# A change to a kernel

A Trainium2 kernel in raw Bass. Each change is traced through the code before it is run; then its result is given, and at the end why.

## The inputs

From the reference program:

~~~python
kernel_name = 'mk_decoder_postln_d1_seqx_r8_44c269'
~~~

The reference program's inputs, by name, type and shape:

~~~text
x: float32 [32, 64, 256]
ctx_512: float32 [32, 64, 64]
L0_attn_Wq: float32 [192, 256]
L0_attn_Wk: float32 [192, 256]
L0_attn_Wv: float32 [384, 256]
L0_attn_Wa: float32 [6, 256]
L0_attn_Wb: float32 [6, 256]
L0_attn_A_log: float32 [6]
L0_attn_dt_bias: float32 [6]
L0_attn_conv_q_w: float32 [192, 1, 4]
L0_attn_conv_k_w: float32 [192, 1, 4]
L0_attn_conv_v_w: float32 [384, 1, 4]
L0_attn_Wg: float32 [384, 256]
L0_attn_norm_w: float32 [64]
L0_attn_Wo: float32 [256, 384]
L0_xattn_q_norm_w: float32 [256]
L0_xattn_k_norm_w: float32 [64]
L0_xattn_w_out: float32 [256, 256]
L0_ffn_wa: float32 [256, 16]
L0_ffn_rg: float32 [16, 256, 128]
L0_ffn_rgb: float32 [16, 128]
L0_ffn_rw1: float32 [16, 256, 128]
L0_ffn_rb1: float32 [16, 128]
L0_ffn_rw2: float32 [16, 128, 256]
L0_ffn_rb2: float32 [16, 256]
L0_ffn_sg: float32 [2, 256, 128]
L0_ffn_sgb: float32 [2, 128]
L0_ffn_sw1: float32 [2, 256, 128]
L0_ffn_sb1: float32 [2, 128]
L0_ffn_sw2: float32 [2, 128, 256]
L0_ffn_sb2: float32 [2, 256]
~~~

## The kernel

This version passes the check below. Parts that the changes do not touch are left out, as marked.

~~~python
from contextlib import ExitStack
import numpy as np
import concourse.bass as bass
from concourse import mybir
F32 = mybir.dt.float32
BF16 = mybir.dt.bfloat16
U32 = mybir.dt.uint32
ALU = mybir.AluOpType
ACT = mybir.ActivationFunctionType
AXX = mybir.AxisListType.X
B, T, D = 32, 64, 256
NTOK = B * T
P = 128
NT = NTOK // P
KD = D // P
H, DK, DV = 6, 32, 64
HH = H // 2
KR = HH * DK
# ... lines 19 to 24 left out
NCH = 7
# ... lines 26 to 35 left out
BL = 32
# ... lines 37 to 45 left out
C_KM = C_HM + HH
# ... lines 47 to 55 left out
def constants():
# ... lines 57 to 66 left out
    c[:, C_HSEL:C_HSEL + 32] = (p // DK == a) & (a < HH) & (p < KR)
    c[:, C_HM:C_HM + HH] = p // DK == np.arange(HH)[None, :]
# ... lines 69 to 88 left out
W_NORM = W_TAP + NCH * KSZ
# ... lines 90 to 101 left out
def build(nc, xt_d, x_d, ctx_d, consts_d, row_d, col_d, wc_d, wg_d, wo_d, wout_d, wa_d, wexp_d, bias_d, out_d):
    with ExitStack() as ctx:
# ... lines 104 to 115 left out
        scores_dr = nc.dram_tensor("scores_dr", [NT, P, H * T], F32, kind="Internal").ap()
# ... lines 117 to 120 left out
        inverse_dr = nc.dram_tensor("inverse_dr", [B, 2, BL, 2, HH * BL], F32, kind="Internal").ap()
# ... lines 122 to 128 left out
        xT = sb("xT", KD * NTOK)
        xn = sb("xn", NT * D)
        arena = sb("arena", 4 * NTOK)
# ... lines 132 to 153 left out
        xT3 = xT[:].rearrange("p (k n) -> p k n", k=KD)
# ... lines 155 to 162 left out
        T_G, T_C, T_NK, T_RQ, T_A, T_B = range(6)
        stats = small[:, 6 * NT * H:7 * NT * H]
        rq_tab = small[:, 7 * NT * H:7 * NT * H + NT]
        s_cst = dma_sem("weights_and_constants_in")
        s_wg = dma_sem("gate_weights_in")
        s_wo = dma_sem("out_weights_in")
        s_xt = [dma_sem(f"xt_in{g}") for g in range(NG)]
        s_xn = dma_sem("x_and_context_in")
        s_sc_out = [dma_sem(f"scores_out{u}") for u in range(2)]
        s_blk_in = dma_sem("blocks_in")
        s_inv_out = dma_sem("inverse_out")
        s_out = [dma_sem(f"out_done{u}") for u in range(2)]
        s_pair_in = [dma_sem(f"pair_in{b}") for b in range(2)]
        s_idb = counted("dve", "bf16_masks_ready")
        s_xs = counted("pool", "group_staged")
        s_gmm = counted("pe", "gate_projected")
        s_gev = counted("act", "gate_evacuated")
        s_proj = counted("pe", "channels_projected")
        s_tap0 = counted("act", "first_tap_done")
        s_tap = counted("dve", "taps_summed")
        s_conv = counted("dve", "convolved")
        s_silu = counted("act", "channels_activated")
        s_sq = counted("pool", "squares_ready")
        s_ss = counted("pe", "square_sums_ready")
        s_ssev = counted("act", "square_sums_evacuated")
        s_sst = counted("pe", "square_sums_turned")
        s_n2 = counted("dve", "square_sums_by_token")
        s_vtr = counted("pe", "values_turned")
        s_vev = counted("act", "values_by_token")
        s_gk = counted("act", "gating_act_step")
        s_gd = counted("dve", "gating_dve_step")
        s_pw = counted("pool", "pool_weight_step")
        xs = work[:, 0:KD * GT].rearrange("p (k n) -> p k n", k=KD)
        ybuf = work[:, 1024:1024 + 4 * GT].rearrange("p (j n) -> p j n", j=4)
        vs = work[:, 3072:3072 + 3 * GT].rearrange("p (j n) -> p j n", j=3)
        sqs = work[:, 4608:4608 + 4 * GT].rearrange("p (j n) -> p j n", j=4)
        ssb = work[:, 6656:6656 + GT]
        BANK = [0, 1, 2, 3, 0, 1, 2]
        taps = colp[:, W_TAP:W_TAP + NCH * KSZ].rearrange("p (j k) -> p j k", k=KSZ)
        def bank_free(j, g):
            return NCH * g + (j - 4 if j >= 4 else min(j + 4, 6 if j < 3 else 3) - NCH if j < 3 else 3 - NCH) + 1
        kst = work[:, 0:2 * 2 * P].rearrange("p (u f n) -> p u f n", u=2, f=2)
        blk = work[:, 512:512 + 2 * 2 * 2 * HH * P].rearrange("p (u f q h n) -> p u f q h n", u=2, f=2, q=2, h=HH)
        gst = work[:, 3584:3584 + 2 * H * T].rearrange("p (u h t) -> p u h t", u=2, h=H)
        est = work[:, 4352:4352 + 2 * H * T].rearrange("p (u h t) -> p u h t", u=2, h=H)
        rst = work[:, 5120:5120 + 2 * H * T].rearrange("p (u h t) -> p u h t", u=2, h=H)
        ast = work[:, 5888:5888 + 2 * H * T].rearrange("p (u h t) -> p u h t", u=2, h=H)
        s_kst = counted("act", "keys_staged")
        s_kblk = counted("pool", "key_blocks_ready")
        s_qblk = counted("dve", "query_blocks_ready")
        s_gst = counted("pool", "decays_spread")
        s_dmm = counted("pe", "decay_sums_ready")
        s_kmm = counted("pe", "products_ready")
        s_e = counted("act", "decay_factors_ready")
        s_ec = counted("dve", "weighted_factors_ready")
        s_rs = counted("dve", "system_ready")
        s_as = counted("dve", "attention_ready")
        rb = arena[:, 0:HH * BL * BL].rearrange("p (h i t) -> p h i t", h=HH, i=BL)
        nb_flat = arena[:, HH * BL * BL:2 * HH * BL * BL]
        nb = nb_flat.rearrange("p (i h t) -> p h i t", h=HH, i=BL)
        tmp_d = work[:, 7000:7000 + 2 * 256].rearrange("p (h n) -> p h n", h=2)
        tmp_p = work[:, 7512:7512 + 256].rearrange("p (h n) -> p h n", h=1)
        s_invd = counted("dve", "inversion_dve_step")
        s_invp = counted("pool", "inversion_pool_step")
        def invert(eng, sem, h0, nh, tmp):
            eng.memset(nb[:, h0:h0 + nh], 0.0).then_inc(sem, 1)
            eng.wait_ge(sem, at(1))
            for h in range(h0, h0 + nh):
                ins = eng.memset(nb_flat[:, h * BL:h * BL + (HH * BL + 1) * (BL - 1) + 1:HH * BL + 1], 1.0)
            ins.then_inc(sem, 1)
            for k, t in enumerate(range(BL - 1, 0, -1)):
                w = BL - t
                prod = tmp[:, 0:nh, 0:t * w].rearrange("p h (i c) -> p h i c", i=t)
                eng.wait_ge(sem, at(2 + 2 * k))
                eng.tensor_tensor(prod, over(rb[:, h0:h0 + nh, 0:t, t], 3, w), over(nb[:, h0:h0 + nh, t, t:BL], 2, t),
                                  ALU.mult).then_inc(sem, 1)
                eng.wait_ge(sem, at(3 + 2 * k))
                eng.tensor_tensor(nb[:, h0:h0 + nh, 0:t, t:BL], nb[:, h0:h0 + nh, 0:t, t:BL], prod,
                                  ALU.subtract).then_inc(sem, 1)
        at_s = xT[:, 0:1536].rearrange("p (b u h t) -> p b u h t", b=2, u=2, h=H)
        roff = xT[:, 1536:2304].rearrange("p (b u h t) -> p b u h t", b=2, u=2, h=H)
        n32 = xT[:, 2304:3072].rearrange("p (b u h t) -> p b u h t", b=2, u=2, h=H)
        vp = xT[:, 3072:3840].rearrange("p (u h t) -> p u h t", u=2, h=H)
        wsol = arena[:, 6144:6912].rearrange("p (u c) -> p u c", u=2)
        ysb = arena[:, 6912:7680].rearrange("p (u c) -> p u c", u=2)
        og = work[:, 7768:8536].rearrange("p (u c) -> p u c", u=2)
        osq = work[:, 8536:9304].rearrange("p (u c) -> p u c", u=2)
        ogT = work[:, 9304:10072].rearrange("p (u k n) -> p u k n", u=2, k=3)
        xr = work[:, 10072:10584].rearrange("p (u c) -> p u c", u=2)
        sgr = work[:, 10584:11352].rearrange("p (u c) -> p u c", u=2)
        ms = work[:, 11352:11364].rearrange("p (u c) -> p u c", u=2)
        rs = work[:, 11364:11376].rearrange("p (u c) -> p u c", u=2)
        bn = work[:, 11376:11388].rearrange("p (u c) -> p u c", u=2)
        mv = work[:, 11388:11392].rearrange("p (u c) -> p u c", u=2)
        sd = work[:, 11392:11394].rearrange("p (u c) -> p u c", u=2)
        rsd = work[:, 11394:11396].rearrange("p (u c) -> p u c", u=2)
        eps = work[:, 11396:11397]
        s_zero = counted("dve", "correction_banks_cleared")
        s_vp = counted("pool", "scaled_values_ready")
        s_sgr = counted("pool", "scaled_gate_ready")
        s_w0 = counted("pe", "block_solves_ready")
        s_w = counted("act", "block_solves_in_sbuf")
        s_y0 = counted("pe", "coupling_ready")
        s_y = counted("act", "coupling_in_sbuf")
        s_z = counted("pe", "correction_ready")
        s_w2 = counted("dve", "solution_ready")
        s_o = counted("pe", "attended_ready")
        s_og = counted("dve", "gated_ready")
        s_osq = counted("pool", "gated_squares_ready")
        s_ms = counted("dve", "gated_square_sums_ready")
        s_rms = counted("act", "gated_rms_ready")
        s_rr = counted("dve", "gated_scale_ready")
        s_og2 = counted("pool", "normed_ready")
        s_ot = counted("pe", "normed_turned")
# ... lines 277 to 284 left out
        kblk = arena[:, 0:4096].rearrange("p (u f h n) -> p u f h n", u=2, f=2, h=8)
        prob = arena[:, 4096:6144].rearrange("p (u f h k) -> p u f h k", u=2, f=2, h=8)
        probT = arena[:, 6144:8192].rearrange("p (u f c) -> p u f c", u=2, f=2)
# ... lines 288 to 344 left out
        hbuf = arena[:, 0:2 * GT].rearrange("p (u c) -> p u c", u=2)
        ybf = arena[:, 1024:1024 + 2 * GT].rearrange("p (u c) -> p u c", u=2)
        logitT = arena[0:E, 0:NTOK]
        wab = sb("wab", KD * E)
        brow2 = work[:, 4608:4608 + NE * D // 2].bitcast(BF16)
        def route(k):
            return arena[:, 3072 + k * NT * E:3072 + (k + 1) * NT * E].rearrange("p (n e) -> p n e", e=E)
        elog, aff, lower, pick, pick2, spare, chosen, cum, cum2, slot = (route(k) for k in range(10))
        elog_flat = arena[:, 3072:3072 + NT * E]
        best = arena[:, 5632:5632 + 8 * NT].rearrange("p (k n) -> p k n", k=8)
        w_flat = arena[:, 5632 + 5 * NT:5632 + 7 * NT]
        byexp = arena[:, 5760:5760 + 8 * E].rearrange("p (k e) -> p k e", k=8)
        by_tile = arena[:, 6468:6468 + NSLOT * E].rearrange("p (j e) -> p j e", e=E)
        expert_f = arena[:, 7236:7236 + NSLOT]
        bn3 = arena[:, 7284:7332].rearrange("p (b t c) -> p b t c", b=2, t=4)
        mv3 = arena[:, 7332:7348].rearrange("p (b t c) -> p b t c", b=2, t=4)
        sd3 = arena[:, 7348:7356].rearrange("p (b t) -> p b t", b=2)
        ri3 = arena[:, 7356:7364].rearrange("p (b t) -> p b t", b=2)
        ob = arena[:, 0:2 * 4 * D].rearrange("p (b c) -> p b c", b=2)
# ... lines 364 to 392 left out
        s_yh = counted("dve", "slot_product_ready")
        s_yt = counted("pe", "slot_product_turned")
        s_yte = counted("dve", "slot_product_turned_in_sbuf")
        s_yo = counted("pe", "slot_output_ready")
        s_yoe = counted("act", "slot_output_in_sbuf")
        s_f1 = counted("dve", "expert_rows_added")
        s_rw = dma_sem("router_weights_in")
        s_x2 = counted("dve", "second_layernorm_done")
        s_x2t = counted("pe", "tokens_turned")
        s_x2e = counted("act", "tokens_turned_in_sbuf")
        s_lg = counted("pe", "router_logits_by_expert_ready")
        s_lt = counted("act", "router_logits_by_expert_in_sbuf")
        s_lgt = counted("pe", "router_logits_turned")
        s_el = counted("act", "router_exponentials_ready")
        s_rt = counted("dve", "routing_step")
        s_h = counted("pe", "hidden_ready")
        s_ge = counted("act", "gate_branch_ready")
        s_yy = counted("dve", "hidden_product_ready")
        s_eot = counted("pe", "expert_output_tile_ready")
        s_ac = counted("dve", "expert_output_added")
        s_bn3 = counted("dve", "last_layernorm_stats_step")
        s_sd3 = counted("act", "last_layernorm_deviation_ready")
        s_ri3 = counted("dve", "last_layernorm_scale_ready")
        s_ob = counted("dve", "output_rows_ready")
        PIN = 4
        block = ctx.enter_context(nc.Block())
        @block.sync
        def _(sp):
            for v in range(W4):
                sp.sem_inc(s_yout[v], 16)
            for u in range(2):
                sp.sem_inc(s_out[u], 16)
                sp.sem_inc(s_sc_out[u], 16)
            sp.dma_start(xT3[:, :, 0:GT], xt_d.rearrange("(k p) n -> p k n", k=KD)[:, :, 0:GT]).then_inc(s_xt[0], 16)
            sp.dma_start(wg3, wg_d.rearrange("(k p) c -> p k c", k=KD)).then_inc(s_wg, 16)
            sp.dma_start(wc3, wc_d.rearrange("(k p) c -> p k c", k=KD)).then_inc(s_cst, 16)
            sp.dma_start(colp[:], col_d).then_inc(s_cst, 16)
            sp.dma_start(consts[:], consts_d).then_inc(s_cst, 16)
            sp.dma_start(rowp[:], row_d.partition_broadcast(P)).then_inc(s_cst, 16)
            for g in range(1, NG):
                sp.dma_start(xT3[:, :, g * GT:(g + 1) * GT],
                             xt_d.rearrange("(k p) n -> p k n", k=KD)[:, :, g * GT:(g + 1) * GT]).then_inc(s_xt[g], 16)
            sp.dma_start(wo3, wo_d.rearrange("(k p) c -> p k c", k=3)).then_inc(s_wo, 16)
            sp.dma_start(wout3, wout_d.rearrange("(k p) c -> p k c", k=KD)).then_inc(s_wo, 16)
            sp.dma_start(x3, x_d.rearrange("(n p) d -> p n d", p=P)).then_inc(s_xn, 16)
            sp.dma_start(ctxn[:].rearrange("p (n c) -> p n c", c=CKV),
                         ctx_d.rearrange("(n p) c -> p n c", p=P)).then_inc(s_xn, 16)
            sp.dma_start(bsp[:, 0:BPC], bias_d).then_inc(s_brow, 16)
            sp.wait_ge(s_bs, at(1))
            sp.wait_ge(s_xn, 32)
            for j in range(0, NSLOT + 2, 2):
                sp.dma_start(slots_dr[j * P:(j + 2) * P].rearrange("(t p) d -> p t d", p=P), over(zero[:], 1, 2)
                             ).then_inc(s_zero_in, 16)
            sp.wait_ge(s_bs, at(6))
# ... lines 447 to 453 stand in the diff
                    sp.dma_start(scores_dr[bass.ds(n, 1)].rearrange("n p c -> p (n c)"),
                                 rst[:, u].rearrange("p h t -> p (h t)")).then_inc(s_sc_out[u], 16)
# ... lines 456 to 469 stand in the diff
                for f in range(2):
                    p0 = 64 * r + 32 * f
                    sp.dma_start(inverse_dr[:, r, :, f, :], nb_flat[p0:p0 + 32].rearrange("p (i c) -> p i c", i=BL)
                                 ).then_inc(s_inv_out, 16)
            sp.wait_ge(s_inv_out, 16 * 4)
            with sp.Fori(0, NT // 4) as k:
                for b in range(2):
                    i = 2 * k + b
                    sp.wait_ge(s_o, at(2 * (i - 1)))
                    sp.dma_start(at_s[:, b].rearrange("p u h t -> p u (h t)"),
                                 attend_dr[bass.ds(2 * i, 2)].rearrange("n p c -> p n c")).then_inc(s_pair_in[b], 16)
                    for u in range(2):
                        sp.dma_start(roff[:, b, u], scores_dr[bass.ds(2 * i + u, 1)].rearrange(
                            "n p (h q t) -> (n p) h q t", h=H, q=2)[:, :, 1]).then_inc(s_pair_in[b], 16)
                    sp.dma_start(n32[:, b].rearrange("p u h t -> p u (h t)"),
                                 inverse_dr[bass.ds(4 * i, 4)].rearrange("(n s) r i f c -> (s r i) n (f c)", s=2)
                                 ).then_inc(s_pair_in[b], 16)
            with sp.Fori(0, NT // 2) as i:
                for u in range(2):
                    n = 2 * i + u
                    sp.wait_ge(s_vb, at(n - 1))
                    sp.wait_ge(s_invp, at(64))
                    for z in range(2):
                        sp.dma_start(vdup[64 * z:64 * z + 64, u],
                                     ctx_d.rearrange("(n s k) c -> n k s c", s=2, k=T)[bass.ds(n, 1)]
                                     .rearrange("n k s c -> (n k) s c")).then_inc(s_vin[u], 16)
            sp.wait_ge(s_og, at(NT))
            sp.wait_ge(s_rsd, at(NT))
            for e in range(0, E, 4):
                sp.dma_start(wres[:, e * EW:(e + 4) * EW].rearrange("p (e c) -> p e c", e=4),
                             wexp_d[e:e + 4].rearrange("e p c -> p e c")).then_inc(s_wr, 16)
            sp.dma_start(wsh, wexp_d[E:NE].rearrange("e p c -> p e c")).then_inc(s_rw, 16)
            sp.dma_start(wab[:].rearrange("p (k e) -> p k e", k=KD),
                         wa_d.rearrange("(k p) e -> p k e", k=KD)).then_inc(s_rw, 16)
            sp.dma_start(brow2[0:3, :], bias_dr[:, E * 2 * F:]).then_inc(s_rw, 16)
            for b in range(2):
                sp.wait_ge(s_scat[b], 16 + 16 * NT)
            def load_rows(i):
                for v in range(W4):
                    sp.wait_ge(s_xgt, at(W4 * (i - 1) + v + 1))
                    sp.dma_start(xg[:, v, :], slots_dr[bass.ds((W4 * i + v) * P, P)]).then_inc(s_xg[v], 16)
            def store_rows(i):
                for v in range(W4):
                    j = W4 * i + v
                    sp.wait_ge(s_yoe, at(j + 1))
                    sp.dma_start(expert_dr[bass.ds(j * P, P)], yob[:, v, :]).then_inc(s_yout[v], 16)
            load_rows(0)
            load_rows(1)
            with sp.Fori(0, NSLOT // W4 - 2) as i:
                load_rows(i + 2)
                store_rows(i)
            store_rows(NSLOT // W4 - 2)
            store_rows(NSLOT // W4 - 1)
            with sp.Fori(0, NT // 8) as i:
# ... lines 524 to 533 left out
        def _(pe):
# ... lines 535 to 553 left out
            def sum_and_turn(g):
# ... lines 555 to 562 left out
                for j in range(3):
                    pe.wait_ge(s_silu, at(NCH * g + 5 + j))
# ... lines 565 to 584 left out
            project_channels(0, range(NCH))
# ... lines 586 to 588 left out
            with pe.Fori(0, NG - 2) as i:
                project_channels(i + 1, range(4))
                sum_and_turn(i)
                project_channels(i + 1, range(4, NCH))
# ... lines 593 to 595 left out
            project_channels(NG - 1, range(4, NCH))
# ... lines 597 to 599 left out
            pe.wait_ge(s_conv, at(NCH * NG))
            pe.wait_ge(s_idb, at(3))
            alone(pe)
            with pe.Fori(0, NT // 2) as i:
                for u in range(2):
# ... lines 605 to 617 left out
                    for f in range(2):
                        for s in range(2):
                            mm = pe.matmul(ps[64 * s:64 * s + 64, 2 + 2 * u + f, 0:2 * HH * T],
# ... lines 621 to 708 left out
            with pe.Fori(0, NT // 4 - 1) as k:
# ... lines 710 to 783 left out
            with pe.Fori(0, NT // 2 - 2) as i:
# ... lines 785 to 889 left out
                    alone(pe)
                    pe.transpose(ps[:, 2 * v + 1, 0:P], yhb[:, v, :], ident).then_inc(s_yt, 1)
            def outputs(i, which, last=False):
                for v in range(W4):
                    j = W4 * i + v
                    e = which[v]
                    pe.wait_ge(s_yte, at(j + 1))
                    if not last:
                        pe.wait_ge(s_xge, at(j + W4 + 1))
                    alone(pe)
                    o = ps[:, 2 * v, 0:D]
                    pe.matmul(o, onesb[0:3, :], brow2[0:3, bass.ds(e * D, D)], start=True, stop=False)
                    pe.matmul(o, yTb[:, v, :], wres[:, bass.ds(e * EW + 2 * KD * F, D)],
                              start=False, stop=True).then_inc(s_yo, 1)
            turn_rows(0)
            with pe.Fori(0, NSLOT // W4 - 1) as i:
                which = hidden(i)
                turn_rows(i + 1)
                turn_products(i)
                outputs(i, which)
            which = hidden(NSLOT // W4 - 1)
            turn_products(NSLOT // W4 - 1)
            outputs(NSLOT // W4 - 1, which, last=True)
        @block.scalar
        def _(act):
            start_counts(act, "act")
            act.wait_ge(s_cst, 64)
            def keep_gates(g):
                for m in range(SPG):
                    n = SPG * g + m
                    act.wait_ge(s_gmm, at(n + 1))
                    act.activation(sg[:, bass.ds(n * HV, HV)], ps[:, 4 + m % 2, 0:HV], ACT.Silu)
                    act.activation(ab[:, bass.ds(n * 2 * H, 2 * H)], ps[:, 4 + m % 2, HV:NGATE],
                                   ACT.Copy).then_inc(s_gev, 1)
            def first_tap(g, j):
                act.wait_ge(s_proj, at(NCH * g + j + 1))
                act.wait_ge(s_silu, at(bank_free(j, g)))
                act.activation(ybuf[0:ROWS[j], BANK[j], :], ps[0:ROWS[j], BANK[j], :], ACT.Copy,
                               scale=taps[0:ROWS[j], j, KSZ - 1:KSZ]).then_inc(s_tap0, 1)
            def silu(g, j):
                act.wait_ge(s_conv, at(NCH * g + j + 1))
                if j < 4:
                    dst = arena[0:KR, bass.ds(g * GT + j * NTOK, GT)]
                else:
                    dst = vs[:, j - 4, :]
                    act.wait_ge(s_vtr, at(3 * (g - 1) + j - 3))
                act.activation(dst, ybuf[0:ROWS[j], BANK[j], :], ACT.Silu).then_inc(s_silu, 1)
            def keep_sums_values(g):
                act.wait_ge(s_ss, at(g + 1))
                act.wait_ge(s_sst, at(g))
                act.activation(ssb, ps[:, 7, :], ACT.Copy).then_inc(s_ssev, 1)
                for j in range(3):
                    act.wait_ge(s_vtr, at(3 * g + j + 1))
                    act.activation(
# ... lines 944 to 958 stand in the diff
            keep_gates(1)
            with act.Fori(0, NG - 2) as i:
                first_channels(i + 1)
                keep_sums_values(i)
                last_channels(i + 1)
                keep_gates(i + 2)
            first_channels(NG - 1)
            keep_sums_values(NG - 2)
            last_channels(NG - 1)
            keep_sums_values(NG - 1)
            a_t, b_t = tab(T_A), tab(T_B)
            act.wait_ge(s_gd, at(2))
            act.activation(a_t, a_t, ACT.Exp, scale=-1.0).then_inc(s_gk, 1)
            act.activation(b_t, ab3[:, :, H:2 * H], ACT.Exp, scale=-1.0).then_inc(s_gk, 1)
            act.activation(rowp[:, R_ALOG:R_ALOG + H], rowp[:, R_ALOG:R_ALOG + H], ACT.Exp).then_inc(s_gk, 1)
            act.wait_ge(s_gk, at(1))
            act.activation(a_t, a_t, ACT.Ln, bias=1.0).then_inc(s_gk, 1)
            act.wait_ge(s_gd, at(5))
            act.activation(tab(T_NK).rearrange("p (n h) -> p n h", h=H), n23[:, :, H:2 * H],
                           ACT.Sqrt).then_inc(s_gk, 1)
            act.activation(tab(T_RQ).rearrange("p (n h) -> p n h", h=H), n23[:, :, 0:H],
                           ACT.Sqrt, scale=float(DK)).then_inc(s_gk, 1)
            with act.Fori(0, NT // 2) as i:
                for u in range(2):
                    n = 2 * i + u
                    act.wait_ge(s_kmm, at(n - 1))
                    for f in range(2):
                        ins = act.activation(kst[0:KR, u, f, :], arena[0:KR, bass.ds(n * P + (2 + f) * NTOK, P)], ACT.Copy)
                    ins.then_inc(s_kst, 1)
                    act.wait_ge(s_dmm, at(n + 1))
                    act.wait_ge(s_as, at(n - 1))
                    act.activation(est[:, u].rearrange("p h t -> p (h t)"), ps[:, u, 0:H * T], ACT.Exp).then_inc(s_e, 1)
            act.wait_ge(s_zero, at(2))
            act.wait_ge(s_kd, at(2))
            act.activation(rk, rk, ACT.Sqrt, bias=eps, scale=1.0 / CKV).then_inc(s_ka, 1)
            act.wait_ge(s_zero, at(3))
            def keep_solves(i):
                for u in range(2):
                    n = 2 * i + u
                    act.wait_ge(s_w0, at(n + 1))
                    act.wait_ge(s_o, at(n - 1))
                    act.activation(wsol[:, u, :], ps[:, u, 0:HV], ACT.Copy).then_inc(s_w, 1)
            def keep_coupling(i):
                for u in range(2):
                    n = 2 * i + u
                    act.wait_ge(s_y0, at(n + 1))
                    act.wait_ge(s_z, at(n - 1))
                    act.activation(ysb[:, u, :], ps[:, 2 + u, 0:HV], ACT.Copy).then_inc(s_y, 1)
            def head_roots(i):
                for u in range(2):
                    n = 2 * i + u
                    act.wait_ge(s_ms, at(n + 1))
                    act.activation(ms[:, u, :], ms[:, u, :], ACT.Sqrt, bias=eps, scale=1.0 / DV).then_inc(s_rms, 1)
            def keep_heads(i):
# ... lines 1013 to 1025 left out
            with act.Fori(0, NT // 2 - 1) as i:
# ... lines 1027 to 1078 left out
            with act.Fori(0, NT // 2 - 2) as i:
# ... lines 1080 to 1139 left out
            with act.Fori(0, NSLOT // W4 - 1) as i:
# ... lines 1141 to 1145 left out
            with act.Fori(0, NT // 8) as i:
# ... lines 1147 to 1152 left out
        def _(dve):
# ... lines 1154 to 1167 left out
            def convolve(g, tiles):
                for j in tiles:
                    m = NCH * g + j
# ... lines 1171 to 1180 left out
            def keep_sums(g):
                dve.wait_ge(s_sst, at(g + 1))
                for f in range(2):
                    ins = dve.tensor_copy(
                        n2[:, bass.ds(SPG * 2 * H * g, SPG * 2 * H)].rearrange(
                            "p (m q f h) -> p m q f h", m=SPG, q=2, f=2)[:, :, :, f, :],
                        ps[:, 6, :].rearrange("p (m q f c) -> p m q f c", m=SPG, q=2, f=2)[:, :, :, f, 0:HH])
                ins.then_inc(s_n2, 1)
            convolve(0, range(NCH))
            with dve.Fori(0, NG - 1) as i:
                convolve(i + 1, range(4))
                keep_sums(i)
                convolve(i + 1, range(4, NCH))
# ... lines 1194 to 1200 left out
            dve.scalar_tensor_tensor(a_t, g_t, -1.0, g_t, ALU.mult, ALU.max).then_inc(s_gd, 1)
            dve.wait_ge(s_gd, at(2))
            dve.tensor_scalar(g_t, g_t, 0.0, None, ALU.max).then_inc(s_gd, 1)
            dve.wait_ge(s_n2, at(NG))
            dve.tensor_scalar(n2[:], n2[:], 1e-6, None, ALU.add).then_inc(s_gd, 1)
            dve.wait_ge(s_gd, at(4))
            dve.tensor_copy(c_t.rearrange("p (n h) -> p n h", h=H), n23[:, :, H:2 * H]).then_inc(s_gd, 1)
            dve.wait_ge(s_gk, at(4))
            dve.tensor_tensor(g_t, g_t, a_t, ALU.add).then_inc(s_gd, 1)
            dve.wait_ge(s_gd, at(6))
            dve.scalar_tensor_tensor(g_t, g_t, -1.0, over(rowp[:, R_ALOG:R_ALOG + H], 1, NT),
                                     ALU.mult, ALU.mult).then_inc(s_gd, 1)
            dve.scalar_tensor_tensor(c_t, b_t, 1.0, c_t, ALU.add, ALU.mult).then_inc(s_gd, 1)
            dve.wait_ge(s_gd, at(8))
            dve.reciprocal(c_t, c_t).then_inc(s_gd, 1)
            dve.wait_ge(s_gk, at(6))
            dve.reciprocal(tab(T_RQ), tab(T_RQ)).then_inc(s_gd, 1)
            dve.wait_ge(s_gd, at(9))
            def query_blocks(n, u):
                dve.wait_ge(s_kmm, at(n - 1))
                for f in range(2):
                    ins = dve.tensor_tensor(blk[0:KR, u, f, 1], over(arena[0:KR, bass.ds(n * P + f * NTOK, P)], 1, HH),
                                            over(consts[0:KR, C_HM:C_HM + HH], 2, P), ALU.mult)
                ins.then_inc(s_qblk, 1)
            def matrices(i, u):
                n = 2 * i + u
                dve.wait_ge(s_e, at(n + 1))
                dve.tensor_tensor(est[:, u], est[:, u], over(small[:, bass.ds(n * H + T_C * NT * H, H)], 2, T),
                                  ALU.mult).then_inc(s_ec, 1)
                dve.wait_ge(s_ec, at(n + 1))
                dve.wait_ge(s_kmm, at(n + 1))
                prod = ps[:, 2 + 2 * u:4 + 2 * u, 0:2 * HH * T].rearrange("p f (q c) -> p f q c", q=2)
                e2 = est[:, u].rearrange("p (f h) t -> p f (h t)", f=2)
                dve.wait_ge(s_sc_out[u], 32 * i + 16)
                dve.tensor_tensor(rst[:, u].rearrange("p (f h) t -> p f (h t)", f=2), prod[:, :, 0], e2,
                                  ALU.mult).then_inc(s_rs, 1)
                dve.tensor_tensor(ast[:, u].rearrange("p (f h) t -> p f (h t)", f=2), prod[:, :, 1], e2,
                                  ALU.mult).then_inc(s_as, 1)
            query_blocks(0, 0)
            with dve.Fori(0, NT // 2 - 1) as i:
                for u in range(2):
                    query_blocks(2 * i + u + 1, 1 - u)
                    matrices(i, u)
            query_blocks(NT - 1, 1)
            matrices(NT // 2 - 1, 0)
            matrices(NT // 2 - 1, 1)
            dve.wait_ge(s_xn, 32)
            dve.memset(eps, 1e-5).then_inc(s_zero, 1)
            dve.memset(eps16, HD * 1e-5).then_inc(s_zero, 1)
            dve.tensor_tensor(ksq, ctxn[:], ctxn[:], ALU.mult).then_inc(s_kd, 1)
            dve.wait_ge(s_kd, at(1))
            dve.tensor_reduce(rk, ksq.rearrange("p (n c) -> p n c", c=CKV), AXX, ALU.add).then_inc(s_kd, 1)
            dve.wait_ge(s_ka, at(1))
# ... lines 1254 to 1260 stand in the diff
            dve.wait_ge(s_xn, 32)
            def finish_solution(i):
                for u in range(2):
                    n = 2 * i + u
                    dve.wait_ge(s_z, at(n + 1))
                    dve.tensor_tensor(wsol[:, u, :], wsol[:, u, :], ps[:, 4 + u, 0:HV], ALU.subtract).then_inc(s_w2, 1)
            def gate_values(i):
                for u in range(2):
                    n = 2 * i + u
                    dve.wait_ge(s_o, at(n + 1))
                    dve.wait_ge(s_sgr, at(n + 1))
                    dve.wait_ge(s_ot, at(n - 1))
                    dve.tensor_tensor(og[:, u, :], ps[:, 6 + u, 0:HV], sgr[:, u, :], ALU.mult).then_inc(s_og, 1)
            def head_squares(i):
                for u in range(2):
                    n = 2 * i + u
                    dve.wait_ge(s_osq, at(n + 1))
                    dve.wait_ge(s_rr, at(n - 1))
                    dve.tensor_reduce(ms[:, u, :], osq[:, u, :].rearrange("p (h t) -> p h t", h=H), AXX,
                                      ALU.add).then_inc(s_ms, 1)
            def head_scales(i):
                for u in range(2):
                    n = 2 * i + u
                    dve.wait_ge(s_rms, at(n + 1))
                    dve.wait_ge(s_og2, at(n - 1))
                    dve.reciprocal(rs[:, u, :], ms[:, u, :]).then_inc(s_rr, 1)
            def add_residual(i):
                for u in range(2):
                    n = 2 * i + u
                    dve.wait_ge(s_xo, at(n + 1))
                    dve.wait_ge(s_x1, at(n - 1))
                    dve.tensor_tensor(xr[:, u, :], ps[:, u, 0:D], xn[:, bass.ds(n * D, D)], ALU.add).then_inc(s_xr, 1)
            def row_moments(i):
                for u in range(2):
                    n = 2 * i + u
                    dve.wait_ge(s_xr, at(n + 1))
                    dve.wait_ge(s_sd, at(n - 1))
                    dve.bn_stats(bn[:, u, :], xr[:, u, :]).then_inc(s_bn, 1)
                    dve.wait_ge(s_bn, at(2 * n + 1))
                    alone(dve)
                    dve.bn_aggr(mv[:, u, :], bn[:, u, :]).then_inc(s_bn, 1)
            def norm_rows(i):
                for u in range(2):
                    n = 2 * i + u
                    dve.wait_ge(s_sd, at(n + 1))
                    dve.reciprocal(rsd[:, u, :], sd[:, u, :]).then_inc(s_rsd, 1)
                    dve.wait_ge(s_rsd, at(n + 1))
                    dve.tensor_scalar(xn[:, bass.ds(n * D, D)], xr[:, u, :], mv[:, u, 0:1], rsd[:, u, :],
                                      ALU.subtract, ALU.mult).then_inc(s_x1, 1)
                    dve.scalar_tensor_tensor(rq_tab[:, bass.ds(n, 1)], mv[:, u, 1:2], rsd[:, u, :], rsd[:, u, :],
                                             ALU.mult, ALU.mult).then_inc(s_rq, 1)
            finish_solution(0)
            gate_values(0)
            head_squares(0)
            head_scales(0)
            with dve.Fori(0, NT // 2 - 1) as i:
# ... lines 1317 to 1367 left out
            with dve.Fori(0, NT // 2 - 1) as i:
# ... lines 1369 to 1465 left out
            with dve.Fori(0, NSLOT // W4) as i:
# ... lines 1467 to 1500 left out
            with dve.Fori(0, NT // 8) as i:
# ... lines 1502 to 1506 left out
        def _(pool):
            start_counts(pool, "pool")
            def stage_group(g):
                pool.wait_ge(s_gmm, at(SPG * g))
                pool.tensor_copy(xs, xT3[:, :, bass.ds(g * GT, GT)]).then_inc(s_xs, 1)
            def square_channels(g):
                for j in range(4):
                    pool.wait_ge(s_silu, at(NCH * g + j + 1))
                    pool.wait_ge(s_ss, at(g))
                    src = arena[0:KR, bass.ds(g * GT + j * NTOK, GT)]
                    pool.tensor_tensor(sqs[0:KR, j, :], src, src, ALU.mult).then_inc(s_sq, 1)
            pool.wait_ge(s_xt[0], 16)
            stage_group(0)
            for g in range(1, NG):
                pool.wait_ge(s_xt[g], 16)
            with pool.Fori(0, NG - 1) as i:
                stage_group(i + 1)
                square_channels(i)
            square_channels(NG - 1)
            pool.wait_ge(s_cst, 64)
            pool.wait_ge(s_wo, 32)
            pool.tensor_scalar(wo[:], wo[:], colp[:, W_NORM:W_NORM + 1], None, ALU.mult).then_inc(s_pw, 1)
            pool.wait_ge(s_bs, at(1))
            for b in range(2):
                pool.dma_start(slots_dr[(NSLOT + 2 + b) * P:(NSLOT + 3 + b) * P], zero[:]).then_inc(s_scat[b], 16)
            pool.wait_ge(s_gd, at(9))
            pool.wait_ge(s_ss, at(NG))
            with pool.Fori(0, NT // 2) as i:
                for u in range(2):
                    n = 2 * i + u
                    pool.wait_ge(s_dmm, at(n - 1))
                    pool.tensor_tensor(gst[:, u], over(small[:, bass.ds(n * H + T_G * NT * H, H)], 2, T),
                                       over(tmask, 1, H), ALU.mult).then_inc(s_gst, 1)
                    pool.wait_ge(s_kmm, at(n - 1))
                    for f in range(2):
                        ins = pool.tensor_tensor(blk[0:KR, u, f, 0],
                                                 over(arena[0:KR, bass.ds(n * P + (2 + f) * NTOK, P)], 1, HH),
                                                 over(consts[0:KR, C_HM:C_HM + HH], 2, P), ALU.mult)
                    ins.then_inc(s_kblk, 1)
            def turned(ins):
                ins.then_inc(s_kp, 1)
            for w0, nh, (cosw, sinw) in ((R_QN, NH, rope_q), (R_KN, NKV, rope_k)):
                w = rowp[:, w0:w0 + nh * HD]
                turned(pool.tensor_tensor(cosw.rearrange("p (h c) -> p h c", h=nh), w.rearrange("p (h c) -> p h c", h=nh),
                                          over(consts[:, C_COS:C_COS + HD], 1, nh), ALU.mult))
                for z in range(2):
                    turned(pool.tensor_tensor(sinw.rearrange(halves, h=nh, z=2)[:, :, z],
                                              w.rearrange(halves, h=nh, z=2)[:, :, 1 - z],
                                              over(consts[:, C_SIN + 8 * z:C_SIN + 8 * z + 8], 1, nh), ALU.mult))
            pool.wait_ge(s_kp, at(6))
            pool.wait_ge(s_kd, at(4))
            turned(pool.tensor_tensor(kt1.rearrange("p (n c) -> p n c", c=CKV), ctx3, over(rope_k[0], 1, NT), ALU.mult))
            for h in range(NKV):
                for z in range(2):
                    a, b = HD * h + 8 * z, HD * h + 8 * (1 - z)
                    turned(pool.tensor_tensor(kt2.rearrange("p (n c) -> p n c", c=CKV)[:, :, a:a + 8], ctx3[:, :, b:b + 8],
# ... lines 1563 to 1569 stand in the diff
                    n = 2 * i + u
                    pool.wait_ge(s_w0, at(n - 1))
                    pool.tensor_tensor(vp[:, u], vt[:, bass.ds(n * HV, HV)].rearrange("p (h t) -> p h t", h=H),
                                       over(small[:, bass.ds(n * H + T_NK * NT * H, H)], 2, DV), ALU.mult).then_inc(s_vp, 1)
            def scale_gate(i):
                for u in range(2):
                    n = 2 * i + u
                    pool.wait_ge(s_og, at(n - 1))
                    pool.tensor_tensor(sgr[:, u, :].rearrange("p (h t) -> p h t", h=H),
                                       sg[:, bass.ds(n * HV, HV)].rearrange("p (h t) -> p h t", h=H),
                                       over(small[:, bass.ds(n * H + T_RQ * NT * H, H)], 2, DV), ALU.mult).then_inc(s_sgr, 1)
            def square_heads(i):
                for u in range(2):
                    n = 2 * i + u
                    pool.wait_ge(s_og, at(n + 1))
                    pool.wait_ge(s_ms, at(n - 1))
                    pool.tensor_tensor(osq[:, u, :], og[:, u, :], og[:, u, :], ALU.mult).then_inc(s_osq, 1)
            def norm_heads(i):
                for u in range(2):
                    n = 2 * i + u
                    pool.wait_ge(s_rr, at(n + 1))
                    o3 = og[:, u, :].rearrange("p (h t) -> p h t", h=H)
                    pool.wait_ge(s_osq, at(n + 1))
                    pool.tensor_tensor(o3, o3, over(rs[:, u, :], 2, DV), ALU.mult).then_inc(s_og2, 1)
            scale_values(0)
            scale_gate(0)
            with pool.Fori(0, NT // 2 - 1) as i:
                scale_values(i + 1)
                square_heads(i)
                norm_heads(i)
                scale_gate(i + 1)
            square_heads(NT // 2 - 1)
            norm_heads(NT // 2 - 1)
            pool.wait_ge(s_kp, at(16))
            def rotate_queries(i):
                for u in range(2):
                    n = 2 * i + u
                    pool.wait_ge(s_kqt, at(n - 1))
                    pool.wait_ge(s_x1, at(n + 1))
                    row = xn[:, bass.ds(n * D, D)]
                    pool.tensor_tensor(qt1[:, u, :], row, rope_q[0], ALU.mult)
                    for z in range(2):
                        ins = pool.tensor_tensor(qt2[:, u, :].rearrange(halves, h=NH, z=2)[:, :, z],
                                                 row.rearrange(halves, h=NH, z=2)[:, :, 1 - z],
                                                 rope_q[1].rearrange(halves, h=NH, z=2)[:, :, z], ALU.mult)
                        ins.then_inc(s_qr, 1)
                    pool.wait_ge(s_qr, at(3 * n + 2))
                    pool.tensor_tensor(qr[:, u, :], qt1[:, u, :], qt2[:, u, :], ALU.add).then_inc(s_qr, 1)
            def block_keys(i):
                for u in range(2):
                    n = 2 * i + u
                    pool.wait_ge(s_kqe, at(n + 1))
                    pool.wait_ge(s_sc, at(2 * (n - 1)))
                    for f in range(2):
# ... lines 1624 to 1639 left out
            with pool.Fori(0, NT // 2 - 1) as i:
# ... lines 1641 to 1646 left out
            with pool.Fori(0, NT // 8) as i:
# ... lines 1648 to 1660 left out
            with pool.Fori(0, NT // 8) as i:
# ... lines 1662 to 1672 left out
def kernel(**inputs):
# ... lines 1674 to 1682 left out
    for j in range(NCH):
# ... lines 1684 to 1710 left out
    return r.results[0]["out_dram"].reshape(B, T, D)
~~~

## The check

Each version is built for the chip and then run in the instruction-level simulator with its race detector on. The run must end, and the outputs must be finite and agree with the reference within bounds. A version can fail by a data race, a semaphore race, a deadlock, NaN or inf, wrong values, a read of memory that it has not written, or a refusal by the build. The simulator fills memory that was never written with NaN and refuses most reads of bytes that still belong to an earlier tile.

## Change 1, to the kernel above

~~~diff
--- before.py
+++ after.py
@@ -447,7 +447,8 @@
             sp.dma_start(bias_dr.rearrange("k (p c) -> p k c", p=P), bsb[:].rearrange("p (k c) -> p k c", k=3)).then_inc(s_brow, 16)
             sp.wait_ge(s_brow, 32)
             sp.dma_start(brow[0:3, :], bias_dr[:, 0:E * 2 * F]).then_inc(s_brow, 16)
-            with sp.Fori(0, NT // 2) as i:
+            rows = scores_dr.rearrange("n (s r i) (f h q t) -> r f q (n s) h i t", s=2, r=2, f=2, h=HH, q=2)
+            def store_matrices(i):
                 for u in range(2):
                     n = 2 * i + u
                     sp.wait_ge(s_rs, at(n + 1))
@@ -456,14 +457,21 @@
                     sp.wait_ge(s_as, at(n + 1))
                     sp.dma_start(attend_dr[bass.ds(n, 1)].rearrange("n p c -> p (n c)"),
                                  ast[:, u].rearrange("p h t -> p (h t)")).then_inc(s_sc_out[u], 16)
-            for u in range(2):
-                sp.wait_ge(s_sc_out[u], 32 * (NT // 2) + 16)
-            rows = scores_dr.rearrange("n (s r i) (f h q t) -> r f q (n s) h i t", s=2, r=2, f=2, h=HH, q=2)
-            for r in range(2):
-                for f in range(2):
-                    p0 = 64 * r + 32 * f
-                    for h in range(HH):
-                        sp.dma_start(rb[p0:p0 + 32, h], rows[r, f, r, :, h]).then_inc(s_blk_in, 16)
+            def load_blocks(b0, b1):
+                for u in range(2):
+                    sp.wait_ge(s_sc_out[u], b1 // 2 * 16 + 16)
+                for r in range(2):
+                    for f in range(2):
+                        p0 = 64 * r + 32 * f
+                        for h in range(HH):
+                            sp.dma_start(rb[p0 + b0:p0 + b1, h], rows[r, f, r, b0:b1, h]).then_inc(s_blk_in, 16)
+            CUT = 3 * NT // 8
+            with sp.Fori(0, CUT) as i:
+                store_matrices(i)
+            load_blocks(0, 4 * CUT)
+            with sp.Fori(0, NT // 2 - CUT) as i:
+                store_matrices(i + CUT)
+            load_blocks(4 * CUT, B)
             sp.wait_ge(s_invd, at(64))
             sp.wait_ge(s_invp, at(64))
             for r in range(2):
@@ -944,15 +952,14 @@
                         vt[:, bass.ds(SPG * HV * g, SPG * HV)].rearrange("p (m c) -> p m c", m=SPG)[:, :, j * P:(j + 1) * P],
                         ps[:, 6, :].rearrange("p (m c) -> p m c", m=SPG), ACT.Copy).then_inc(s_vev, 1)
             def first_channels(g):
-                first_tap(g, 0)
-                for j in range(1, 4):
+                for j in range(4):
                     first_tap(g, j)
-                    silu(g, j - 1)
             def last_channels(g):
                 for j in range(4, NCH):
+                    silu(g, j - 4)
                     first_tap(g, j)
-                    silu(g, j - 1)
-                silu(g, NCH - 1)
+                for j in range(NCH - 4, NCH):
+                    silu(g, j)
             keep_gates(0)
             first_channels(0)
             last_channels(0)
@@ -1254,7 +1261,7 @@
             dve.reciprocal(rk, rk).then_inc(s_kd, 1)
             dve.wait_ge(s_kd, at(3))
             dve.tensor_tensor(ctx3, ctx3, over(rk, 2, CKV), ALU.mult).then_inc(s_kd, 1)
-            dve.wait_ge(s_blk_in, 16 * 12)
+            dve.wait_ge(s_blk_in, 2 * 16 * 12)
             invert(dve, s_invd, 0, 2, tmp_d)
             dve.wait_ge(s_as, at(NT))
             dve.memset(ps[:, 4:6, :], 0.0).then_inc(s_zero, 1)
@@ -1563,7 +1570,7 @@
                                               over(rope_k[1][:, a:a + 8], 1, NT), ALU.mult))
             pool.wait_ge(s_kp, at(15))
             turned(pool.tensor_tensor(krope[:], kt1, kt2, ALU.add))
-            pool.wait_ge(s_blk_in, 16 * 12)
+            pool.wait_ge(s_blk_in, 2 * 16 * 12)
             invert(pool, s_invp, 2, 1, tmp_p)
             def scale_values(i):
                 for u in range(2):
~~~

### Trace

1. The hunks in order.
 - Hunk 1 (sync): the store loop body becomes `store_matrices(i)`. It touches `scores_dr`, `attend_dr`, `rst`, `ast`, `s_rs`, `s_as` and `s_sc_out`. `rows` moves up.
 - Hunk 2 (sync): the loop is split at `CUT = 3 * NT // 8`. `load_blocks(b0, b1)` loads `rb` (arena columns) in two parts and increments `s_blk_in`.
 - Hunk 3 (scalar): `first_channels` and `last_channels` reorder `first_tap` and `silu`. They touch `ybuf`, PSUM banks 0 to 3, `s_tap0` and `s_silu`.
 - Hunks 4 and 5: DVE and pool wait for `2 * 16 * 12` on `s_blk_in`.

2. Constants. NTOK = 32·64 = 2048, P = 128, NT = 16, H = 6, HH = 3, KR = 96, BL = 32. `ybuf` spans 1024 to 3072 with 4·GT, which fits GT = 512. CUT = 48 // 8 = 6.

3. Store loop counts. The first trips run i = 0..5, n = 0..11; the second run `i + CUT` = 6, 7, n = 12..15. Each trip adds 32 to `s_sc_out[u]`, over an initial 16 from `sp.sem_inc(s_sc_out[u], 16)`. After trip 0 it is 48, after trip 5 it is 208, after trip 7 it is 272. `load_blocks(0, 24)` waits for 24 // 2 · 16 + 16 = 208, and `load_blocks(24, 32)` waits for 272. Both equal the total of everything issued to date, so no later DMA can fill the count early, as the Trainium skill's DMA page warns for shared semaphores. The DVE wait `32 * i + 16` is unchanged and still matches. This closes.

4. DRAM side of the loads. `rows` has (n s) as its batch axis, b = 2n + s. Batches 0..23 are tiles n = 0..11, exactly the tiles stored by trips 0..5. Batches 24..31 are n = 12..15. The source of each load was therefore written before its wait passes. Shapes: `rb[p0 + b0:p0 + b1, h]` is [24, 32, 32] and then [8, 32, 32], matching `rows[r, f, r, b0:b1, h]`. Partitions start at p0 in {0, 32, 64, 96}, and the second part at p0 + 24; all lie within 128, and DMA moves them. Closed.

5. `s_blk_in` count. Each `load_blocks` issues 2·2·3 = 12 DMAs; two calls issue 24, that is 384 = 2·16·12. Both consumers wait for 384. Closed. It also means `invert` starts after all loads, so its clearing of `nb` comes late enough.

6. SBUF side of the early load. Which bytes does `rb` occupy, and does anyone still need them? `rb = arena[:, 0:HH * BL * BL]` is columns 0..3071: h = 0 takes 0..1023, h = 1 takes 1024..2047, h = 2 takes 2048..3071. The same arena holds the activated channels, written by `dst = arena[0:KR, bass.ds(g * GT + j * NTOK, GT)]`: j = 0 in 0..2047, j = 1 in 2048..4095, j = 2 and 3 from 4096.

7. Who reads those channels. `query_blocks(n, u)` reads `arena[0:KR, bass.ds(n * P + f * NTOK, P)]` for f = 0, 1.
 - Tile 0, f = 0: columns 0..127, and the read is long done by trip 6.
 - Tile 12, f = 0: 1536..1663. Tile 13: 1664..1791. Tile 14: 1792..1919. Tile 15: 1920..2047. All lie inside `rb` h = 1.
 - f = 1 for these tiles begins at 3584, beyond `rb`.
 - The key reads on scalar and pool use `(2 + f) * NTOK`, from 4096, also beyond it.
 In partitions, the read covers 0..95, while the first load writes 0..23, 32..55, 64..87 and 96..119. The overlap is real for tiles 12 to 15, f = 0.

8. Is every such read done before the first load? The DVE loop calls `query_blocks(2 * i + u + 1, 1 - u)` before `matrices(i, u)`. At i = 5, u = 1 it reads tile 12, then runs `matrices` for n = 11. The load waits on the stores of n = 11, which wait on `s_rs` and `s_as` at 12. So the tile 12 read is ordered before the load; only that one closes.

9. Tile 13 is read at i = 6, u = 0, after `matrices(5, 1)`. Its wait is `dve.wait_ge(s_kmm, at(n - 1))`, n = 13, so 12 products. Tile 14 is read at i = 6, u = 1, with 13 products. Tile 15 is read after the loop, with 14. None of these waits names `s_blk_in`. In the other direction, the load's gate is `s_sc_out[0]` and `s_sc_out[1]` at 208, which needs nothing from DVE past n = 11. So the DMA write to columns 1024..2047 and the DVE reads of tiles 13 to 15 have no ordering in either direction.

10. Could an indirect path order them? `matrices(6, u)` waits for `s_sc_out[u]` at 32·6 + 16 = 208, the same value the load awaits, so it says only that the stores landed. `matrices(7, u)` waits for 240, which needs the stores of trip 6. Sync issues those after the 12 load DMAs, but `matrices(7, u)` comes on DVE after the reads of tiles 13 to 15, so its wait is too late to order them. In any case an order of load before read would replace the query values with system blocks. In the old code the single load waited for the total after the last trip, so every `query_blocks` had finished. That protection is gone.

11. Scalar reorder. `first_tap(g, j)` for j = 4..6 waits `bank_free` = 7g + j − 3, met by `silu(g, j - 4)` issued just before it. For j = 0..2 the wait is 7(g−1) + j + 5, and for j = 3 it is 7(g−1) + 4, all from the previous group. For g = 1: 5, 6, 7 and 4, all within the seven silus of group 0. The order on `s_silu` and on `s_tap0` stays 0..6. `silu` for j = 4..6 waits `s_vtr` up to 3(g−1) + j − 3, which PE supplies in `sum_and_turn(g - 1)`.

12. Could the reorder deadlock? PE's `sum_and_turn(i)` needs the previous group's `s_silu`, and scalar's `keep_sums_values(i)` comes before `last_channels(i + 1)`, so group i's sums wait on nothing from group i + 1's silus in the printed lines. Part of `convolve` and `project_channels` is left out, so their waits are not judged. Nothing printed closes a cycle.

13. Weighing. The counts, shapes and semaphores agree. The one firm fault is the first `load_blocks` writing arena columns 1024..2047 while DVE may still read query tiles 13 to 15 from columns 1664..2047. It is unordered on every schedule. The detector should meet it at the first overlapping access, ahead of any comparison of outputs. Wrong values would be the second form. The forecast is a data race on the arena in SBUF.

Verdict before the run: it fails with a data race (chance of passing: 4 in 100).

### Result

The version failed with a data race.

~~~text
RaceCondition: Single-core race (core 0)
WRITE(arena) without proper synchronization with prior op READ(arena) which is DVE instruction #174, but this WRITE is only synchronized with DVE instructions through #173. The current op is SDMA packets on HWDGE queue of SP (qSPDynamicHW) engines 0,1,2,3,4,5,6,7,8,9,10,11 (#66 on engine 0).
Prior Instruction I-4154 : DVE TensorTensor out=[dt.float32@work_set+2432:[[12288, 96], [1, 384]]] in=[dt.float32@arena_set:R[DVE_tmp_4161][[8192, 96], [0, 3], [1, 128]], dt.float32@consts_set+480:[[893, 96], [1, 3], [0, 128]]] op=AluOpType.mult 
Current Instruction I-139 :  SP DMACopy out=[dt.float32@arena_set+1024:[[8192, 24], [32, 32], [1, 32]]] in=[dt.float32@scores_dr_set+64:[[24576, 24], [384, 32], [1, 32]]] queue=qSPDynamicHW mode=Copy oob_is_err=True cce_op=AluOpType.bypass single_packet=False ant_dge_precooked=True  update:S[blocks_in]+=16
~~~

## Trying a fix

Steps 7 to 9 found it. `arena_set+1024` over 24 partitions is the early h = 1 load; `work_set+2432` is `blk` u = 1, f = 0, q = 1, an odd query tile, 13 or 15. Only h = 1 must wait for the last trip; h = 0 and 2 need not.

~~~diff
--- before.py
+++ after.py
@@ -464,6 +464,7 @@
                     for f in range(2):
                         p0 = 64 * r + 32 * f
-                        for h in range(HH):
-                            sp.dma_start(rb[p0 + b0:p0 + b1, h], rows[r, f, r, b0:b1, h]).then_inc(s_blk_in, 16)
+                        for h in range(0, HH, 1 if b1 == B else 2):
+                            c0 = 0 if h == 1 else b0
+                            sp.dma_start(rb[p0 + c0:p0 + b1, h], rows[r, f, r, c0:b1, h]).then_inc(s_blk_in, 16)
             CUT = 3 * NT // 8
             with sp.Fori(0, CUT) as i:
@@ -1262,5 +1263,5 @@
             dve.wait_ge(s_kd, at(3))
             dve.tensor_tensor(ctx3, ctx3, over(rk, 2, CKV), ALU.mult).then_inc(s_kd, 1)
-            dve.wait_ge(s_blk_in, 2 * 16 * 12)
+            dve.wait_ge(s_blk_in, 16 * 20)
             invert(dve, s_invd, 0, 2, tmp_d)
             dve.wait_ge(s_as, at(NT))
@@ -1571,5 +1572,5 @@
             pool.wait_ge(s_kp, at(15))
             turned(pool.tensor_tensor(krope[:], kt1, kt2, ALU.add))
-            pool.wait_ge(s_blk_in, 2 * 16 * 12)
+            pool.wait_ge(s_blk_in, 16 * 20)
             invert(pool, s_invp, 2, 1, tmp_p)
             def scale_values(i):
~~~

Early loads now write columns 0..1023 and 2048..3071, which query reads use only for tiles 0 to 7. All of h = 1 loads after `s_as` reaches 16, behind the read of tile 15. The count becomes 8 + 12 = 20 DMAs, 320 on `s_blk_in`, and both consumers wait for that. The risk left is another user of those columns in left-out lines, or a fault the first one hid; both look unlikely. Chance of passing: 90 in 100.

The patched version passed the check.

The run confirms that the split by head closes the race; the patched version was not run on a chip. It cures the fault, but gives up the early load of h = 1: 4 of the 12 early DMAs, whose rows now load with the last part. "Only h = 1 must wait for the last trip" is too strong: the read of tile 15 precedes `matrices(7, 0)`, so waiting for that read would do. The scalar reorder passed here, untested alone.

## Why change 1 failed

A load must be ordered after the writes of its source data and also after every earlier reader and writer of the bytes it overwrites. Before the change, the wait for 272 did both, since every query read precedes on DVE the last `matrices` calls, whose results the last stores wait for. The wait for 208 covers the early source and the query reads through tile 12, but not the reads of tiles 13 to 15. The fault is not only the simulator's: the Trainium skill's architecture page calls unsynchronised concurrent access to one memory a real hazard. The failing version was not run there.

The trace in hindsight. The forecast was right. Step 9 decided it: the load's gate of 208 "needs nothing from DVE past n = 11". Step 8's closure for tile 12 holds too.

The store counts (48, 208, 272), the 24 loads giving 384 in the failing version, and the `bank_free` values recount correctly. The patched version keeps the store split and the scalar reorder and passes, which supports steps 3, 11 and 12 in the simulator. It issues 20 loads for 320, so it does not test step 5's count. Step 2 infers GT from the layout because its definition is left out; step 11's PE supply and step 12 lean on left-out lines, as step 12 says in part.

To carry over. When a load is moved to an earlier point, list every access that still needs the old contents of the bytes its destination aliases, and check that the load is ordered after all of those accesses, not only after the writes of its source data.
